# A change to a kernel

A Trainium2 kernel in Tile for eight cores. Each change is traced through the code before it is run; then its result is given, and at the end why.

## The inputs

From the reference program:

~~~python
kernel_name = 'mk_seq_postln_d2_jaxref_r4_4c2688'
~~~

The reference program's inputs, by name, type and shape, before any split over the cores:

~~~text
L0_attn_x: bfloat16 [2, 1024, 512]
L0_attn_Wk: bfloat16 [512, 512]
L0_attn_Wv: bfloat16 [512, 512]
L0_attn_Wr: bfloat16 [512, 512]
L0_attn_Wo: bfloat16 [512, 512]
L0_attn_time_decay: bfloat16 [16, 32]
L0_attn_time_first: bfloat16 [16, 32]
L0_ffn_SU_ug: bfloat16 [512]
L0_ffn_SU_dp: bfloat16 [2048]
L0_ffn_Wscale_ug: bfloat16 [4096]
L0_ffn_Wscale_dp: bfloat16 [512]
L0_ffn_W_up: bfloat16 [2048, 512]
L0_ffn_W_gate: bfloat16 [2048, 512]
L0_ffn_W_down: bfloat16 [512, 2048]
L1_attn_qkv_w: bfloat16 [1536, 512]
L1_attn_qkv_b: bfloat16 [1536]
L1_attn_out_w: bfloat16 [512, 512]
L1_attn_out_b: bfloat16 [512]
L1_ffn_router_w: bfloat16 [8, 512]
L1_ffn_shared_gate: bfloat16 [352, 512]
L1_ffn_shared_up: bfloat16 [352, 512]
L1_ffn_shared_down: bfloat16 [512, 352]
L1_ffn_w_gate: bfloat16 [8, 352, 512]
L1_ffn_w_up: bfloat16 [8, 352, 512]
L1_ffn_w_down: bfloat16 [8, 512, 352]
~~~

## The kernel

This version passes the check below. Parts that the changes do not touch are left out, as marked.

~~~python
import math
import ml_dtypes
import numpy as np
import concourse.bass as bass
from concourse import mybir
ALL = ("core_a", "core_b", "hbm")
GRP = [list(range(8))]
F32 = mybir.dt.float32
BF = mybir.dt.bfloat16
ACT = mybir.ActivationFunctionType
ALU = mybir.AluOpType
AX = mybir.AxisListType
BFNP = ml_dtypes.bfloat16
# ... lines 14 to 47 left out
def kernel(tc, ins, outs):
# ... lines 49 to 61 left out
    c_sel = nc.inline_tensor(sel.reshape(9, 3168).astype(BFNP), name="c_sel")
# ... lines 63 to 65 left out
    ):
        def T(shape, dt=BF, name=None):
            return sb.tile(shape, dt, name=name)
        cursor = {}
        def O_(region, shape, dt=BF, name=None, at=None):
            size = int(np.prod(shape[1:])) * (4 if dt == F32 else 2)
            size = (size + 31) // 32 * 32
            base = REGION[region] + (cursor.get(region, 0) if at is None else at)
            if at is None:
                cursor[region] = cursor.get(region, 0) + size
            return ov_pool.tile(shape, dt, name=name, offset=base)
        chain = []
        def bcast(dst, src, pattern, form):
            with tc.collective(replica_groups=GRP, shared_outs=[dst], sems=1, stream=len(chain)) as cc:
                (recv,) = cc.sems
                inc = cc.remote_dma_broadcast_einops(dst, src, remote_sem=recv, **{form: pattern})
                cc.wait_inc(recv, inc, acquire=[dst])
# ... lines 83 to 91 left out
        ld = nc.sync.dma_start
        idle = T([128, 512], BF, "idle")
        nc.vector.memset(idle[:], 0.0)
        tdff = T([128, 4], F32, "tdff")
# ... lines 96 to 98 left out
        ld(out=consts[:], in_=c_const[:, :])
        ident = consts[:, 0:128]
        had = consts[:, 128:384].rearrange("p (a b) -> p a b", a=2)
        tri_t = consts[:, 384:512]
        wkvr = O_("early", [128, 3, 512], BF, "wkvr")
        ld(out=wkvr[:, 0, :], in_=ins["L0_attn_Wk"][:, :])
        x_at = cursor["early"]
        x = O_("early", [128, 8, 512], BF, "x")
        xv = ins["L0_attn_x"][0].rearrange("(n p) h -> p n h", p=128)
        for n in range(2):
            ld(out=x[:, 2 * n : 2 * n + 2, :], in_=xv[:, 2 * n : 2 * n + 2, :])
        tdf = T([128, 2], BF, "tdf")
        ld(out=tdf[:, 0:1], in_=ins["L0_attn_time_decay"].rearrange("h (s o) -> (h s) o", o=1))
        ld(out=tdf[:, 1:2], in_=ins["L0_attn_time_first"].rearrange("h (s o) -> (h s) o", o=1))
        ld(out=wkvr[:, 1, :], in_=ins["L0_attn_Wv"][:, :])
        ld(out=wkvr[:, 2, :], in_=ins["L0_attn_Wr"][:, :])
        for n in range(2, 4):
            ld(out=x[:, 2 * n : 2 * n + 2, :], in_=xv[:, 2 * n : 2 * n + 2, :])
        wo_r = O_("early", [64, 512], BF, "wo_r")
        ld(out=wo_r[:], in_=ins["L0_attn_Wo"][:, :])
        gu_r = O_("early", [128, 2, 2, 512], BF, "gu_r")
        for g, k in enumerate(("L0_ffn_W_gate", "L0_ffn_W_up")):
            ld(out=gu_r[:, g, :, :], in_=ins[k].rearrange("(a p) h -> p a h", p=128))
        wd_r = O_("early", [64, 2048], BF, "wd_r")
        ld(out=wd_r[:], in_=ins["L0_ffn_W_down"][:, :])
        moe_r = O_("ffn", [88, 2, 4, 512], BF, "moe_r", at=48 * 1024)
        moe_h = O_("ext", [44, 2, 512], BF, "moe_h")
        for g, (wk, sk) in enumerate((("L1_ffn_w_gate", "L1_ffn_shared_gate"), ("L1_ffn_w_up", "L1_ffn_shared_up"))):
            ld(out=moe_r[:, g, :, :], in_=ins[wk][0].rearrange("(a p) h -> p a h", p=88))
            ld(out=moe_h[:, g, :], in_=ins[sk][:, :])
        qkv_r = O_("ext", [64, 3, 512], BF, "qkv_r")
        ld(
            out=qkv_r[:],
            in_=ins["L1_attn_qkv_w"].rearrange("(a p) h -> p a h", p=512)[bass.ds(pid * 64, 64), :, :],
        )
        md_r = O_("ext", [64, 8, 396], BF, "md_r")
        ld(out=md_r[:, :, 0:352], in_=ins["L1_ffn_w_down"].rearrange("e h i -> h e i"))
        ld(out=md_r[:, :, 352:396], in_=ins["L1_ffn_shared_down"].rearrange("h (e i) -> h e i", e=8))
        vecs = T([52, 128], BF, "vecs")
        ld(out=vecs[48:52, :], in_=ins["L0_ffn_SU_ug"].rearrange("(n p) -> n p", p=128))
        ld(out=vecs[0:32, :], in_=ins["L0_ffn_Wscale_ug"].rearrange("(n p) -> n p", p=128))
        ld(out=vecs[32:48, :], in_=ins["L0_ffn_SU_dp"].rearrange("(n p) -> n p", p=128))
        wsdp = T([64, 1], BF, "wsdp")
        ld(out=wsdp[:], in_=ins["L0_ffn_Wscale_dp"].rearrange("(n o) -> n o", o=1))
        ow_r = O_("ext", [64, 512], BF, "ow_r")
        ld(out=ow_r[:], in_=ins["L1_attn_out_w"][:, :])
        rt_r = T([8, 512], BF, "rt_r")
        ld(out=rt_r[:], in_=ins["L1_ffn_router_w"][:, :])
        xres = O_("early", [128, 2, 512], BF, "xres")
        ld(
            out=xres[:], in_=ins["L0_attn_x"][0, bass.ds((pid % 4) * 256, 256), :].rearrange("(t p) h -> p t h", p=128)
# ... lines 150 to 162 stand in the diff
        nc.gpsimd.memset(ones[:], 1.0)
        eps5 = T([128, 1], F32, "eps5")
        nc.gpsimd.memset(eps5[:], 1e-5)
        eps6 = T([128, 1], F32, "eps6")
        nc.gpsimd.memset(eps6[:], 1e-6)
        with tc.manual_schedule(engines=ORDERED), tc.psum_pool(name="psA", bufs=1) as psA:
            def bank(dt=F32, name="bk"):
                if dt == F32:
                    return psA.tile([128, 512], F32, name=name, tag="bk", bufs=8)
                return psA.tile([128, 1024], BF, name=name, tag="bk", bufs=8)
            def V_(out, in_):
                nc.vector.tensor_copy(out, in_)
            def A_(out, in_):
                nc.scalar.copy(out, in_)
            def keep_busy(dst, n):
                for _ in range(n):
                    nc.tensor.matmul(dst, idle[:, 0:128], idle[:], start=True, stop=True)
            keep_busy(bank(F32, "warm")[:], 7)
            wT = O_("early", [128, 3, 4, 128], BF, "wT")
            xT = O_("early", [128, 4, 1024], BF, "xT")
            rw = O_("early", [128, 2, 4, 256], BF, "rw")
            wt_s = O_("early", [128, 1024], F32, "wt_s")
            wv_s = O_("early", [128, 1024], F32, "wv_s")
            den = O_("early", [128, 1024], F32, "den")
            num = O_("early", [128, 1024], F32, "num")
            th = O_("early", [128, 1024], BF, "th")
            gu_s = O_("early", [128, 2, 2, 4, 128], BF, "gu_s")
            def prep_w(n, cp):
                pt = bank(BF, "ptw")
                for k in range(4):
                    nc.tensor.transpose(pt[:, k * 128 : (k + 1) * 128], wkvr[:, n, k * 128 : (k + 1) * 128], ident)
                cp(wT[:, n].rearrange("p k o -> p (k o)"), pt[:, 0:512])
            def prep_x(n0, cp):
                pt = bank(BF, "ptx")
                for j in range(2):
                    for k in range(4):
                        nc.tensor.transpose(
                            pt[:, (k * 2 + j) * 128 : (k * 2 + j + 1) * 128],
                            x[:, n0 + j, k * 128 : (k + 1) * 128],
                            ident,
# ... lines 203 to 208 left out
            def proj(half, n):
                sl = slice(half * 512, half * 512 + 512)
                pk = bank(F32, f"p{n}")
                for k in range(4):
                    nc.tensor.matmul(pk[:], wT[:, n, k, :], xT[:, k, sl], start=(k == 0), stop=(k == 3))
                if n == 0:
                    nc.scalar.activation(wt_s[:, sl], pk[:], ACT.Exp)
                if n == 2:
# ... lines 217 to 244 stand in the diff
            prep_x(0, V_)
            nc.scalar.activation(tdff[:, 2:3], tdf[:, 0:1], ACT.Exp)
            nc.scalar.activation(tdff[:, 0:1], tdff[:, 2:3], ACT.Exp, scale=-1.0)
            nc.scalar.activation(tdff[:, 1:2], tdf[:, 1:2], ACT.Exp)
            prep_x(2, A_)
            prep_w(1, V_)
            prep_w(2, V_)
            prep_x(4, V_)
            prep_x(6, A_)
            proj(0, 0)
            pv0 = proj(0, 1)
            proj(0, 2)
            mix(0, pv0)
            h4 = _hadamard(4)
            def gu_t(k, cp):
                pt = bank(BF, "ptgu")
                for g in range(2):
                    for hf in range(2):
                        c0 = (g * 2 + hf) * 128
                        nc.tensor.transpose(pt[:, c0 : c0 + 128], gu_r[:, g, hf, k * 128 : (k + 1) * 128], ident)
                cp(
                    gu_s[:, :, :, k, :].rearrange("p h g i -> p g h i"),
                    pt[:, 0:512].rearrange("p (g h i) -> p g h i", g=2, h=2),
                )
            proj(1, 0)
            wo_s = O_("early", [128, 4, 64], BF, "wo_s")
            pt = bank(BF, "ptwo")
            for k in range(4):
                nc.tensor.transpose(pt[:, k * 64 : (k + 1) * 64], wo_r[:, k * 128 : (k + 1) * 128], ident[0:64, 0:64])
# ... lines 274 to 303 stand in the diff
            su_ug = T([128, 4], F32, "su_ug")
            rtT = T([128, 4, 8], BF, "rtT")
            for k in range(4):
                nc.tensor.transpose(ptv[:, 64 + k * 8 : 72 + k * 8], rt_r[:, k * 128 : (k + 1) * 128], ident[0:8, 0:8])
            ptwd = bank(BF, "ptwd")
            for j in range(16):
                nc.tensor.transpose(ptwd[:, j * 64 : (j + 1) * 64], wd_r[:, j * 128 : (j + 1) * 128], ident[0:64, 0:64])
            ptq = bank(BF, "ptq")
            for k in range(4):
                for a in range(3):
                    c0 = k * 192 + a * 64
                    nc.tensor.transpose(ptq[:, c0 : c0 + 64], qkv_r[:, a, k * 128 : (k + 1) * 128], ident[0:64, 0:64])
                c0 = 768 + k * 64
                nc.tensor.transpose(ptq[:, c0 : c0 + 64], ow_r[:, k * 128 : (k + 1) * 128], ident[0:64, 0:64])
            ptm = {}
            for g in range(2):
                for kk in range(2):
                    pt = bank(BF, "ptm")
                    for k2 in range(2):
                        ks = slice((kk * 2 + k2) * 128, (kk * 2 + k2 + 1) * 128)
                        for a in range(4):
                            c0 = k2 * 400 + a * 88
                            nc.tensor.transpose(pt[:, c0 : c0 + 88], moe_r[:, g, a, ks], ident[0:88, 0:88])
                        c0 = k2 * 400 + 352
                        nc.tensor.transpose(pt[:, c0 : c0 + 44], moe_h[:, g, ks], ident[0:44, 0:44])
# ... lines 329 to 331 left out
            for part in range(2):
                pt = bank(BF, "ptmd")
                for j in range(16 if part == 0 else 9):
                    b = part * 16 + j
                    w = min(128, 3168 - b * 128)
                    nc.tensor.transpose(pt[0:w, j * 64 : (j + 1) * 64], mdf[:, b * 128 : b * 128 + w], ident[0:64, 0:64])
                ptmd.append(pt)
            A_(vT[:], ptv[:, 0:52])
            A_(su_ug[:], ptv[:, 48:52])
# ... lines 341 to 346 stand in the diff
            A_(wsB[:], pb[:, 0:64])
            qkv_s = T([128, 4, 192], BF, "qkv_s")
            ow_s = T([128, 4, 64], BF, "ow_s")
            A_(qkv_s[:].rearrange("p k i -> p (k i)"), ptq[:, 0:768])
            A_(ow_s[:].rearrange("p k o -> p (k o)"), ptq[:, 768:1024])
            mg_s = [T([128, 4, 396], BF, f"mg_s{g}") for g in range(2)]
            for g in range(2):
                for kk in range(2):
                    (A_, V_)[kk](
                        mg_s[g][:, 2 * kk : 2 * kk + 2, :],
# ... lines 357 to 395 stand in the diff
            def sm(dt=F32, name="sm"):
                if dt == F32:
                    return ps.tile([128, 512], F32, name=name, tag="sm", bufs=2)
                return ps.tile([128, 1024], BF, name=name, tag="sm", bufs=2)
            def accum(t, name):
                return ps.tile([128, 512], F32, name=name, tag=f"acc{t}", bufs=1)
# ... lines 402 to 407 left out
            def rstd_dve(mv):
                v, y0, a, y1 = mv[:, 4:5], mv[:, 5:6], mv[:, 6:7], mv[:, 7:8]
                nc.vector.tensor_scalar(v, mv[:, 1:2], 1e-5, 256.0, ALU.add, ALU.mult)
                nc.vector.tensor_scalar(
                    y0.bitcast(mybir.dt.int32), v.bitcast(mybir.dt.int32), -0.5, float(0x5F3759DF), ALU.mult, ALU.add
                )
                nc.vector.scalar_tensor_tensor(a, y0, v, y0, ALU.mult, ALU.mult)
                nc.vector.scalar_tensor_tensor(y1, a, 3.0, y0, ALU.subtract, ALU.mult)
                nc.vector.scalar_tensor_tensor(a, y1, v, y1, ALU.mult, ALU.mult)
                nc.vector.scalar_tensor_tensor(mv[:, 2:3], a, 12.0, y1, ALU.subtract, ALU.mult)
            def rstd_act(mv):
                nc.scalar.activation(mv[:, 4:5], mv[:, 1:2], ACT.Ln, bias=eps5[:])
                nc.scalar.activation(mv[:, 2:3], mv[:, 4:5], ACT.Exp, scale=-0.5)
            def ln_apply(mv, pre, dst_bf):
                nc.vector.tensor_scalar(dst_bf, pre, mv[:, 0:1], mv[:, 2:3], ALU.subtract, ALU.mult)
            def ln_f32(mv, pre, dst_f32):
                nc.vector.scalar_tensor_tensor(mv[:, 3:4], mv[:, 0:1], -1.0, mv[:, 2:3], ALU.mult, ALU.mult)
                nc.scalar.activation(dst_f32, pre, ACT.Identity, bias=mv[:, 3:4], scale=mv[:, 2:3])
            def xb_tile(name):
                return sb.tile([128, 512], BF, name=name, tag="xb", bufs=2)
            def transpose_tokens(src, name):
                dst = sb.tile([128, 4, 128], BF, name=name + "T", tag="xTt", bufs=4)
                pt = sm(BF, "pt" + name)
                for k in range(4):
                    nc.tensor.transpose(pt[:, k * 128 : (k + 1) * 128], src[:, k * 128 : (k + 1) * 128], ident)
                nc.vector.tensor_copy(dst[:].rearrange("p k j -> p (k j)"), pt[:, 0:512])
                return dst
            pre = [T([128, 512], F32, f"pre{t}") for t in range(2)]
            x1 = [T([128, 512], F32, f"x1_{t}") for t in range(2)]
            x2 = [T([128, 512], F32, f"x2_{t}") for t in range(2)]
# ... lines 438 to 440 left out
            def wo_mm(t):
                po = sm(F32, "po")
                nc.tensor.matmul(po[:], ident, xres[:, t, :], start=True, stop=False)
# ... lines 444 to 449 left out
            QKV = T([128, 4, 8, 192], BF, "QKV")
            OW = T([128, 8, 256], BF, "OW")
# ... lines 452 to 454 left out
            def ffn_up(t, j):
                if j == 0:
                    acc[t] = accum(t, f"acc{t}")
                pgu = big("pgu")
                sil = [sb.tile([128, 128], BF, name="sil", tag="sil", bufs=12) for m in range(4)]
                hT[t][j] = O_("ffn", [128, 4, 128], BF, f"hT{t}{j}", at=48 * 1024 + (t * 4 + j) * 1024)
# ... lines 461 to 472 left out
                for m in range(4):
                    hf, R = order[4 * j + m]
                    ia = 2 * R + hf
                    nc.scalar.activation(
                        sil[m][:], pgu[:, 0, m * 128 : (m + 1) * 128], ACT.Silu, scale=vT[:, 16 + ia : 17 + ia]
                    )
                for m in range(4):
                    hf, R = order[4 * j + m]
                    ia = 2 * R + hf
                    nc.vector.scalar_tensor_tensor(
                        hT[t][j][:, m, :],
                        pgu[:, 1, m * 128 : (m + 1) * 128],
                        wsu[:, ia : ia + 1],
                        sil[m][:],
                        ALU.mult,
                        ALU.mult,
# ... lines 489 to 493 left out
            def ffn_ln(t):
                nc.vector.tensor_tensor(pre[t][:], acc[t][:], x1[t][:], ALU.add)
                x2b = xb_tile("x2b")
                mv = ln_stats(pre[t][:])
                (rstd_dve, rstd_act)[t](mv)
                ln_apply(mv, pre[t][:], x2b[:])
# ... lines 500 to 528 stand in the diff
                signed = sb.tile([128, 4, 128], BF, name="x1sT", tag="xTt", bufs=4)
                pt = ps.tile([128, 1024], BF, name="ptx1", tag="acc0", bufs=1)
                for k in range(4):
                    nc.tensor.transpose(pt[:, k * 128 : (k + 1) * 128], src[:, k * 128 : (k + 1) * 128], ident)
                for k in range(4):
                    nc.vector.tensor_scalar(
                        signed[:, k, :], pt[:, k * 128 : (k + 1) * 128], su_ug[:, k : k + 1], None, ALU.mult
                    )
                return signed
            def had_mm(signed):
                ph = ps.tile([128, 512], F32, name="ph", tag="acc1", bufs=1)
                for a in range(4):
                    for a2 in range(4):
                        s = 0 if h4[a, a2] > 0 else 1
                        nc.tensor.matmul(
                            ph[:, a * 128 : (a + 1) * 128], had[:, s, :], signed[:, a2, :], start=(a2 == 0), stop=(a2 == 3)
                        )
                dst = sb.tile([128, 4, 128], BF, name="x1T", tag="xTt", bufs=4)
                nc.scalar.activation(
# ... lines 548 to 566 stand in the diff
            WD = O_("ffn", [128, 8, 1024], BF, "WD")
            bcast(WD[:], wd_s[:].rearrange("p a o -> p (a o)"), "R p f -> S p R f", "repeat")
            WDv = WD[:].rearrange("p r (a o) -> p a r o", a=16)
            bcast(QKV[:], qkv_s[:], "R p k i -> S p k R i", "repeat")
            bcast(OW[:], ow_s[:].rearrange("p k o -> p (k o)"), "R p f -> S p R f", "repeat")
            ffn_up(0, 1)
            MG = [O_("moe", [128, 4, 8, 396], BF, f"MG{g}") for g in range(2)]
            bcast(MG[0][:], mg_s[0][:], "R p k i -> S p k R i", "repeat")
# ... lines 575 to 578 left out
                ffn_down(0, j)
            x2b, mv0 = ffn_ln(0)
            ffn_up(1, 1)
            ffn_down(1, 0)
            x2T0 = transpose_tokens(x2b, "x2")
# ... lines 584 to 589 stand in the diff
            bcast(MG[1][:], mg_s[1][:], "R p k i -> S p k R i", "repeat")
            kT = [O_("late", [64, 8, 128], BF, f"kT{t}", at=t * 2048) for t in range(2)]
            def k_rows(t):
                for b in range(2):
                    nc.vector.tensor_copy(kT[t][:, b * 4 : b * 4 + 4, :], QKM[t][64:128, b * 4 : b * 4 + 4, 0:128])
            sc = 1.0 / math.sqrt(32.0)
# ... lines 596 to 600 left out
            for t in range(2):
                for n, bk in enumerate(BANKS[t]):
                    c = 0
                    for j, s0 in bk:
                        for s in range(s0, 4):
                            where[t][(j, s)] = (n, c)
                            c += 128
# ... lines 608 to 614 stand in the diff
                for j, s0 in BANKS[t][n]:
                    w = (4 - s0) * 128
                    for h in range(2):
                        hp = slice(h * 32, h * 32 + 32)
                        nc.tensor.matmul(
                            pss[:, h, c : c + w],
                            kT[j % 2][hp, b * 4 + j // 2, :],
                            QKM[t][hp, b * 4 + s0 : b * 4 + 4, 0:128],
                            start=True,
                            stop=True,
                            tile_position=(h * 32, 0),
                        )
# ... lines 627 to 641 stand in the diff
                    last = 2 * s + t
                    for j in range(last + 1):
                        n, c = where[t][(j, s)]
                        nc.tensor.matmul(
                            pv[:, s, h, 0:33],
                            P[n][:, h, c : c + 128],
# ... lines 648 to 651 left out
            def normalise(t, b, pvt):
                pv = pvt[:, 0:272].rearrange("p (s h d) -> p s h d", s=4, h=2)
                rec = sb.tile([128, 4, 2], F32, name="rec", tag="rec", bufs=2)
                nc.vector.reciprocal(rec[:], pv[:, :, :, 32])
# ... lines 656 to 658 left out
                nc.vector.scalar_tensor_tensor(in_rng[t][:, b * 8 : b * 8 + 8], recf, 1e25, in_lo[:], ALU.is_lt, ALU.mult)
                nc.vector.tensor_tensor(
                    o_s[t][:, b * 4 : b * 4 + 4, :, :],
                    pv[:, :, :, 0:32],
                    rec[:].unsqueeze(3).to_broadcast([128, 4, 2, 32]),
                    ALU.mult,
                )
            in_rng = [T([128, 16], BF, f"in_rng{t}") for t in range(2)]
            count = [T([1, 1], mybir.dt.int32, f"count{t}") for t in range(2)]
            def count_rows(t):
                pct = sm(F32, "pct")
                nc.tensor.matmul(pct[0:1, 0:16], ones[:, 0:1], in_rng[t][:], start=True, stop=True)
                with nc.allow_low_precision("a count up to 2048 is exact"):
                    nc.vector.tensor_reduce(count[t][:], pct[0:1, 0:16], AX.X, ALU.add)
            def exact_attention(t):
# ... lines 674 to 678 left out
                with tc.If(good < 2048):
                    L = 36 * 1024 + 512
                    neg = O_("late", [128, 2, 128], BF, f"neg{t}", at=L)
                    kA = O_("late", [64, 2, 4, 128], BF, f"kA{t}", at=L + 512)
                    qA = O_("late", [64, 512], BF, f"qA{t}", at=L + 2560)
                    Pj = O_("late", [128, 8, 512], BF, f"Pj{t}", at=L + 3584)
                    oA = O_("late", [33, 512], BF, f"oA{t}", at=L + 11776)
                    st = O_("late", [128, 8], F32, f"st{t}", at=L + 12800)
                    nm = O_("late", [128, 4], BF, f"nm{t}", at=L + 12832)
                    rc = O_("late", [128, 4], F32, f"rc{t}", at=L + 12864)
                    nc.vector.tensor_tensor(neg[:, 0, :], tri_t, ident, ALU.subtract)
                    nc.vector.tensor_scalar(neg[:, 0, :], neg[:, 0, :], -1e30, None, ALU.mult)
# ... lines 691 to 695 left out
                    for b in range(2):
                        for h in range(2):
# ... lines 698 to 719 left out
                            nc.vector.tensor_scalar(nm[:], st[:, 0:4], -1.0, None, ALU.mult)
                            pt = sm(BF, "ptn")
                            for s in range(4):
                                nc.tensor.transpose(pt[0:1, s * 128 : s * 128 + 128], nm[:, s : s + 1], ident)
# ... lines 724 to 730 left out
                            for j, s0 in js:
                                pss = accum(j % 2, "psk")
# ... lines 733 to 735 left out
                                if j % 2 == t:
                                    dg = pss[:, s0 * 128 : s0 * 128 + 128]
                                    nc.vector.tensor_tensor(dg, dg, neg[:, 1, :], ALU.add)
                                nc.scalar.activation(Pj[:, j, s0 * 128 : 512], pss[:, s0 * 128 : 512], ACT.Exp, scale=sc)
                            pv = sm(F32, "pvk")
                            for j, s0 in js:
                                nc.tensor.matmul(
                                    pv[0:33, s0 * 128 : 512],
# ... lines 744 to 748 left out
                            nc.vector.tensor_copy(oA[:], pv[0:33, :])
                            pt = sm(BF, "pto")
                            for s in range(4):
                                nc.tensor.transpose(pt[:, s * 34 : s * 34 + 33], oA[:, s * 128 : s * 128 + 128], ident[0:33, 0:33])
                            pv = pt[:, 0:136].rearrange("p (s d) -> p s d", s=4)
                            nc.vector.reciprocal(rc[:], pv[:, :, 32])
                            nc.vector.tensor_tensor(
                                o_s[t][:, b * 4 : b * 4 + 4, h, :],
                                pv[:, :, 0:32],
                                rc[:].unsqueeze(2).to_broadcast([128, 4, 32]),
                                ALU.mult,
                            )
            def o_exchange(t):
                bcast(O[t][:], o_s[t][:].rearrange("p s h d -> p s (h d)"), "R p S d -> S p R d", "rearrange")
            OWv = OW[:].rearrange("p r (k o) -> p k r o", k=4)
            x3 = x1
# ... lines 765 to 771 stand in the diff
            def out_ln(t, po2):
                nc.vector.tensor_tensor(pre[t][:], po2[:], x2[t][:], ALU.add)
                x3b = xb_tile("x3b")
                mv = ln_stats(pre[t][:])
# ... lines 776 to 784 stand in the diff
                plg = sm(F32, "plg")
                for k in range(4):
                    nc.tensor.matmul(plg[:, 0:8], x3T[t][:, k, :], rtT[:, k, :], start=(k == 0), stop=(k == 3))
                lg = sb.tile([128, 8], F32, name="lg", tag="lg", bufs=2)
                m8 = sb.tile([128, 8], F32, name="m8", tag="m8", bufs=2)
# ... lines 790 to 794 left out
                nc.vector.tensor_scalar(ex[:, 9:10], m8[:, 0:1], -1.0, None, ALU.mult)
                nc.scalar.activation(ex[:, 0:8], lg[:], ACT.Exp, bias=ex[:, 9:10], accum_out=ex[:, 8:9])
                nc.vector.reciprocal(ex[:, 8:9], ex[:, 8:9])
                nc.vector.scalar_tensor_tensor(mk[:], lg[:], m8[:, 1:2], ex[:, 0:8], ALU.is_ge, ALU.mult)
                nc.vector.tensor_scalar(comb[:], mk[:], ex[:, 8:9], None, ALU.mult)
                return comb
            def comb_rows(t, comb):
                pt = sm(BF, "ptc")
                nc.tensor.transpose(pt[0:8, 0:128], comb[:], ident)
                nc.vector.tensor_copy(combT[t][0:8, :], pt[0:8, 0:128])
            hE = [O_("late", [128, 26, 128], BF, f"hE{t}", at=4096 + t * 10240) for t in range(2)]
# ... lines 806 to 809 left out
            def moe_mm(t, j):
# ... lines 811 to 813 left out
                pgu = big("pge")
# ... lines 815 to 825 left out
                nc.scalar.activation(tg[0:w, 0:n], pgu[0:w, 0, 0:n], ACT.Tanh, scale=0.5)
                return bs, w, n, pgu, tg
            def moe_gate(t, j, state):
                bs, w, n, pgu, tg = state
                pc = sm(F32, "pc")
                for m, b in enumerate(bs):
                    nc.tensor.matmul(
                        pc[0:w, m * 128 : (m + 1) * 128], sel_t[:, b * 128 : b * 128 + w], combT[t][:], start=True, stop=True
                    )
                nc.vector.scalar_tensor_tensor(tg[0:w, 0:n], tg[0:w, 0:n], 1.0, pc[0:w, 0:n], ALU.add, ALU.mult)
                nc.vector.tensor_tensor(
# ... lines 837 to 839 left out
                    ALU.mult,
# ... lines 841 to 843 left out
            def moe_down(t, j):
                if j == 0:
                    accE[t] = accum(t, f"accE{t}")
# ... lines 847 to 850 left out
            def finish(t):
                nc.vector.scalar_tensor_tensor(pre[t][:], x3[t][:], 2.0, accE[t][:], ALU.mult, ALU.add)
# ... lines 853 to 857 left out
                for c in range(parts):
                    cs = slice(c * w, c * w + w)
                    ln_apply(mv, pre[t][:, cs], y[:, cs])
                    Y = O_("late", [128, 8, w], BF, f"Y{t}{c}", at=(20 * 1024 + 768, c * 4096)[t])
                    bcast(Y[:], y[:, cs], "R p f -> S p R f", "repeat")
                    for r in range(0, 8, 4):
                        nc.sync.dma_start(out=ov[t][:, r : r + 4, cs], in_=Y[:, r : r + 4, :])
# ... lines 865 to 872 stand in the diff
                        pvt[u] = accum(u % 2, "pvt")
                    value_rows(*units[u], Ps[u], pvt[u], s)
                if 3 in rows_:
# ... lines 876 to 890 stand in the diff
            k_rows(1)
            ln_f32(mv1, pre[1][:], x2[1][:])
            S_(0, 2)
            S_(0, 3)
            S_(1, 2)
            V_rows(0, (0, 1))
            S_(1, 3)
            V_rows(0, (2, 3))
            S_(2, 0)
            V_rows(1, (0, 1, 2))
            S_(2, 1)
            V_rows(1, (3,))
            S_(2, 2)
            count_rows(0)
            S_(2, 3)
            exact_attention(0)
            o_exchange(0)
            bcast(MD[1][:], md_s[:, 12:25, :].rearrange("p b o -> p (b o)"), "R p f -> S p R f", "repeat")
            S_(2, 4)
            S_(3, 0)
            V_rows(2, (0, 1))
            S_(3, 1)
            oT0 = transpose_tokens(O[0][:].rearrange("p r d -> p (r d)"), "O")
            V_rows(2, (2,))
            S_(3, 2)
            po2 = out_mm(0, oT0)
            V_rows(2, (3,))
            S_(3, 3)
            S_(3, 4)
            x3b, mv0 = out_ln(0, po2)
            ln_f32(mv0, pre[0][:], x3[0][:])
            V_rows(3, (0, 1))
# ... lines 923 to 934 stand in the diff
            moe_down(0, 0)
            oT1 = transpose_tokens(O[1][:].rearrange("p r d -> p (r d)"), "O")
            moe_up(0, 2)
            moe_down(0, 1)
            x3b1, mv1 = out_ln(1, out_mm(1, oT1))
# ... lines 940 to 957 left out
            nc.scalar.preload_act_table_set("natural_log_exp_and_others")
            moe_down(1, 6)
            finish(1)
~~~

## The check

Each version is built for the chip and then run in the instruction-level simulator with its race detector on. The run must end, and the outputs must be finite and agree with the reference within bounds. A version can fail by a data race, a semaphore race, a deadlock, NaN or inf, wrong values, a read of memory that it has not written, or a refusal by the build. The simulator fills memory that was never written with NaN and refuses most reads of bytes that still belong to an earlier tile. Tile gives a tile its slot at its first write; tiles of one tag take their slots in the order in which the code first writes them, while other ready work may be reordered; a deadlock over slots is found when the kernel is built.

## Change 1, to the kernel above

~~~diff
--- before.py
+++ after.py
@@ -150,13 +150,15 @@
         )
         rope = T([128, 256], F32, "rope")
         ld(out=rope[:], in_=c_rope[:, bass.ds((pid % 4) * 256, 256)])
-        rows = T([1, 1024], BF, "rows")
-        ld(out=rows[:, 0:512], in_=ins["L1_attn_qkv_b"][1024:1536].rearrange("(o n) -> o n", o=1))
-        ld(out=rows[:, 512:1024], in_=ins["L1_attn_out_b"].rearrange("(o n) -> o n", o=1))
-        brow = T([1, 8, 2, 64], BF, "brow")
+        rows = T([128, 1024], BF, "rows")
+        nc.gpsimd.memset(rows[:], 0.0)
+        ld(out=rows[0:1, 0:512], in_=ins["L1_attn_qkv_b"][1024:1536].rearrange("(o n) -> o n", o=1))
+        ld(out=rows[0:1, 512:1024], in_=ins["L1_attn_out_b"].rearrange("(o n) -> o n", o=1))
+        brow = T([128, 8, 2, 64], BF, "brow")
+        nc.gpsimd.memset(brow[:], 0.0)
         for a in range(2):
             ld(
-                out=brow[:, :, a, :],
+                out=brow[0:1, :, a, :],
                 in_=ins["L1_attn_qkv_b"][a * 512 : a * 512 + 512].rearrange("(o s d) -> o s d", o=1, s=8),
             )
         ones = T([128, 128], BF, "ones")
@@ -217,28 +219,32 @@
                     nc.scalar.activation(th[:, sl], pk[:], ACT.Tanh, scale=0.5)
                 return pk
             def mix(half, pv):
+                mixb_den(half)
                 mixa(half, pv)
-                mixb(half)
+                mixb_num(half)
             def mixa(half, pv):
+                sl = slice(half * 512, half * 512 + 512)
+                nc.vector.tensor_tensor(wv_s[:, sl], wt_s[:, sl], pv[:], ALU.mult)
+            def mixb_den(half):
                 sl = slice(half * 512, half * 512 + 512)
                 nc.vector.tensor_scalar(wt_s[:, sl], wt_s[:, sl], em10, e10, ALU.max, ALU.min)
                 if half == 0:
                     nc.vector.tensor_scalar(wt_s[:, 0:1], wt_s[:, 0:1], tdff[:, 1:2], None, ALU.mult)
-                nc.vector.tensor_tensor(wv_s[:, sl], wt_s[:, sl], pv[:], ALU.mult)
-            def mixb(half):
+                dec = tdff[:, 0:1].to_broadcast([128, 512])
+                i0 = 0.0 if half == 0 else den[:, 511:512]
+                nc.vector.tensor_tensor_scan(den[:, sl], dec, wt_s[:, sl], i0, ALU.mult, ALU.add)
+            def mixb_num(half):
                 sl = slice(half * 512, half * 512 + 512)
                 dec = tdff[:, 0:1].to_broadcast([128, 512])
-                i0 = 0.0 if half == 0 else den[:, 511:512]
                 i1 = 0.0 if half == 0 else num[:, 511:512]
-                nc.vector.tensor_tensor_scan(den[:, sl], dec, wt_s[:, sl], i0, ALU.mult, ALU.add)
                 nc.vector.tensor_tensor_scan(num[:, sl], dec, wv_s[:, sl], i1, ALU.mult, ALU.add)
             def inv(half):
                 sl = slice(half * 512, half * 512 + 512)
-                nc.scalar.activation(wt_s[:, sl], den[:, sl], ACT.Ln, bias=eps6[:])
-                nc.scalar.activation(wt_s[:, sl], wt_s[:, sl], ACT.Exp, scale=-1.0)
+                nc.scalar.activation(den[:, sl], den[:, sl], ACT.Ln, bias=eps6[:])
+                nc.scalar.activation(den[:, sl], den[:, sl], ACT.Exp, scale=-1.0)
             def gated(half):
                 sl = slice(half * 512, half * 512 + 512)
-                nc.vector.tensor_tensor(wv_s[:, sl], num[:, sl], wt_s[:, sl], ALU.mult)
+                nc.vector.tensor_tensor(wv_s[:, sl], num[:, sl], den[:, sl], ALU.mult)
                 nc.vector.scalar_tensor_tensor(rv[:, sl], th[:, sl], 1.0, wv_s[:, sl], ALU.add, ALU.mult)
                 nc.vector.tensor_copy(rv2[:, sl], rv[:, sl])
             prep_w(0, V_)
@@ -274,30 +280,25 @@
             nc.scalar.activation(wo_s[:].rearrange("p k o -> p (k o)"), pt[:, 0:256], ACT.Copy, scale=0.5)
             WO = O_("early", [128, 8, 256], BF, "WO")
             bcast(WO[:], wo_s[:].rearrange("p k o -> p (k o)"), "R p f -> S p R f", "repeat")
-            pv1 = proj(1, 1)
-            gu_t(0, A_)
-            gu_t(1, A_)
-            mixa(1, pv1)
-            gu_t(2, V_)
-            gu_t(3, V_)
             proj(1, 2)
             nc.scalar.preload_act_table_set("natural_log_exp_and_others")
+            pv1 = proj(1, 1)
+            mixb_den(1)
+            mixa(1, pv1)
+            mixb_num(1)
             inv(0)
-            wsf = T([64, 1], F32, "wsf")
-            nc.vector.tensor_scalar(wsf[:], wsdp[:], 1.0 / math.sqrt(2048.0), None, ALU.mult)
-            diag = T([64, 64], F32, "diag")
-            nc.vector.tensor_scalar(diag[:], ident[0:64, 0:64], wsf[:, 0:1], None, ALU.mult)
-            onesf = T([64, 128], F32, "onesf")
-            nc.gpsimd.memset(onesf[:], 1.0)
-            mixb(1)
+            inv(1)
+            gu_t(0, V_)
+            gu_t(1, V_)
             gated(0)
-            inv(1)
             gated(1)
             RWD = O_("early", [128, 8, 256], BF, "RWD")
             bcast(RWD[:], rw[:].rearrange("p a q f -> p (a q) f"), "R p S f -> S p R f", "rearrange")
             GU = [O_("ffn", [128, 8, 1024], BF, f"GU{hf}") for hf in range(2)]
             for hf in range(2):
                 bcast(GU[hf][:], gu_s[:, hf].rearrange("p g k i -> p (g k i)"), "R p f -> S p R f", "repeat")
+            gu_t(2, A_)
+            gu_t(3, A_)
             ptv = bank(BF, "ptv")
             nc.tensor.transpose(ptv[:, 0:52], vecs[0:52, :], ident[0:52, 0:52])
             vT = T([128, 52], F32, "vT")
@@ -341,6 +342,12 @@
             A_(rtT[:].rearrange("p k e -> p (k e)"), ptv[:, 64:96])
             wdT = O_("early", [128, 1024], BF, "wdT")
             A_(wdT[:], ptwd[:])
+            wsf = T([64, 1], F32, "wsf")
+            nc.vector.tensor_scalar(wsf[:], wsdp[:], 1.0 / math.sqrt(2048.0), None, ALU.mult)
+            diag = T([64, 64], F32, "diag")
+            nc.vector.tensor_scalar(diag[:], ident[0:64, 0:64], wsf[:, 0:1], None, ALU.mult)
+            onesf = T([64, 128], F32, "onesf")
+            nc.gpsimd.memset(onesf[:], 1.0)
             pb = bank(F32, "pb")
             nc.tensor.matmul(pb[:, 0:64], onesf[:], diag[:], start=True, stop=True)
             wsB = T([128, 64], F32, "wsB")
@@ -357,39 +364,11 @@
                         ptm[g, kk][:, 0:800].rearrange("p (k i) -> p k i", k=2)[:, :, 0:396],
                     )
             keep_busy(bank(F32, "warm")[:], 5)
-            wdv = wdT[:].rearrange("p (ah f) -> p ah f", ah=4)
-            bt0 = O_("early", [128, 16, 64], F32, "bt0", at=x_at)
-            bt1 = O_("early", [128, 16, 64], F32, "bt1", at=x_at + 4096)
-            for ap in range(2):
-                pd = bank(F32, "pd")
-                for u in range(2):
-                    for a2 in range(4):
-                        s = 0 if h4[ap * 2 + u, a2] > 0 else 1
-                        nc.tensor.matmul(
-                            pd[:, u * 256 : (u + 1) * 256], had[:, s, :], wdv[:, a2, :], start=(a2 == 0), stop=(a2 == 3)
-                        )
-                nc.vector.tensor_tensor(
-                    bt0[:, ap * 8 : ap * 8 + 8, :],
-                    pd[:].rearrange("p (j o) -> p j o", o=64),
-                    wsB[:].unsqueeze(1).to_broadcast([128, 8, 64]),
-                    ALU.mult,
-                )
             md_s = T([128, 25, 64], BF, "md_s")
             nc.gpsimd.memset(md_s[:, 24, :], 0.0)
             A_(md_s[:, 0:16, :].rearrange("p b o -> p (b o)"), ptmd[0][:])
             A_(md_s[:, 16:24, :].rearrange("p b o -> p (b o)"), ptmd[1][:, 0:512])
             A_(md_s[0:96, 24, :], ptmd[1][0:96, 512:576])
-            wd_s = O_("early", [128, 16, 64], BF, "wd_s")
-            def wd_stage(s, cur, nxt):
-                d = 1 << s
-                cv = cur[:].rearrange("p (n two d) o -> p n two d o", two=2, d=d)
-                nv = nxt[:].rearrange("p (n two d) o -> p n two d o", two=2, d=d)
-                nc.vector.tensor_tensor(nv[:, :, 0], cv[:, :, 0], cv[:, :, 1], ALU.add)
-                nc.gpsimd.tensor_tensor(nv[:, :, 1], cv[:, :, 0], cv[:, :, 1], ALU.subtract)
-            wd_stage(0, bt0, bt1)
-            wd_stage(1, bt1, wd_s)
-            wsu = T([128, 16], F32, "wsu")
-            nc.vector.tensor_tensor(wsu[:], vT[:, 0:16], vT[:, 32:48], ALU.mult)
         with tc.manual_schedule(engines=ORDERED), tc.psum_pool(name="psB", bufs=1, reuse_waits="tile") as ps:
             def big(name="big"):
                 return ps.tile([128, 2, 512], F32, name=name, tag="big", bufs=2)
@@ -500,29 +479,38 @@
                 return x2b, mv
             QKM = [O_("msg", [128, 8, 196], BF, f"QKM{t}") for t in range(2)]
             qk_s = [O_("msg", [128, 8, 196], BF, f"qk_s{t}") for t in range(2)]
+            qkv_ps = [None, None]
+            def qkv_bias(t):
+                pq, pvp = big("pq"), accum(t, "pvp")
+                for S in range(8):
+                    nc.tensor.matmul(
+                        pq[:, S // 4, (S % 4) * 128 : (S % 4 + 1) * 128],
+                        brow[:, S].rearrange("o a d -> o (a d)"),
+                        ones[:],
+                        start=True,
+                        stop=False,
+                    )
+                nc.tensor.matmul(pvp[:], ones[:], rows[:, 0:512], start=True, stop=False)
+                qkv_ps[t] = (pq, pvp)
             def qkv(t, x2T):
                 v34 = qk_s[t][:, :, 128:196].rearrange("p s (h d) -> p s h d", h=2)
                 nc.gpsimd.memset(qk_s[t][:, :, 128:196], 1.0)
+                pq, pvp = qkv_ps[t]
                 for half in range(2):
-                    pq = sm(F32, "pq")
                     for s4 in range(4):
                         S = half * 4 + s4
-                        dst = pq[:, s4 * 128 : (s4 + 1) * 128]
+                        dst = pq[:, half, s4 * 128 : (s4 + 1) * 128]
                         for k in range(4):
-                            nc.tensor.matmul(dst, QKV[:, k, S, 0:128], x2T[:, k, :], start=(k == 0), stop=False)
-                        nc.tensor.matmul(
-                            dst, brow[:, S].rearrange("o a d -> o (a d)"), ones[0:1, :], start=False, stop=True
-                        )
+                            nc.tensor.matmul(dst, QKV[:, k, S, 0:128], x2T[:, k, :], start=False, stop=(k == 3))
                     nc.vector.tensor_tensor(
                         qk_s[t][:, half * 4 : half * 4 + 4, 0:128],
-                        pq[:].rearrange("p (s f) -> p s f", s=4),
+                        pq[:, half].rearrange("p (s f) -> p s f", s=4),
                         rope[:, t * 128 : (t + 1) * 128].unsqueeze(1).to_broadcast([128, 4, 128]),
                         ALU.mult,
                     )
-                pvp = accum(t, "pvp")
-                for k in range(4):
-                    nc.tensor.matmul(pvp[:], x2T[:, k, :], QKV[:, k, :, 128:192], start=(k == 0), stop=False)
-                nc.tensor.matmul(pvp[:], ones[0:1, :], rows[:, 0:512], start=False, stop=True)
+                    if half == 0:
+                        for k in range(4):
+                            nc.tensor.matmul(pvp[:], x2T[:, k, :], QKV[:, k, :, 128:192], start=False, stop=(k == 3))
                 nc.scalar.copy(v34[:, :, :, 0:32], pvp[:].rearrange("p (s h d) -> p s h d", s=8, h=2))
                 bcast(QKM[t][:], qk_s[t][:], "R p S f -> S p R f", "rearrange")
             def had_t(src):
@@ -548,19 +536,53 @@
                     dst[:].rearrange("p k j -> p (k j)"), ph[:], ACT.Copy, scale=1.0 / math.sqrt(512.0)
                 )
                 return dst
+            wdv = wdT[:].rearrange("p (ah f) -> p ah f", ah=4)
+            bt0 = O_("early", [128, 16, 64], F32, "bt0", at=x_at)
+            bt1 = O_("early", [128, 16, 64], F32, "bt1", at=x_at + 4096)
+            pdt = []
+            def wd_mm():
+              pdt.append(big("pd"))
+              for ap in range(2):
+                for u in range(2):
+                    for a2 in range(4):
+                        s = 0 if h4[ap * 2 + u, a2] > 0 else 1
+                        nc.tensor.matmul(
+                            pdt[0][:, ap, u * 256 : (u + 1) * 256], had[:, s, :], wdv[:, a2, :], start=(a2 == 0), stop=(a2 == 3)
+                        )
+            def wd_scale(ap):
+                nc.vector.tensor_tensor(
+                    bt0[:, ap * 8 : ap * 8 + 8, :],
+                    pdt[0][:, ap].rearrange("p (j o) -> p j o", o=64),
+                    wsB[:].unsqueeze(1).to_broadcast([128, 8, 64]),
+                    ALU.mult,
+                )
+            wd_s = O_("early", [128, 16, 64], BF, "wd_s")
+            def wd_stage(s, cur, nxt):
+                d = 1 << s
+                cv = cur[:].rearrange("p (n two d) o -> p n two d o", two=2, d=d)
+                nv = nxt[:].rearrange("p (n two d) o -> p n two d o", two=2, d=d)
+                nc.vector.tensor_tensor(nv[:, :, 0], cv[:, :, 0], cv[:, :, 1], ALU.add)
+                nc.gpsimd.tensor_tensor(nv[:, :, 1], cv[:, :, 0], cv[:, :, 1], ALU.subtract)
             po0, po1 = wo_mm(0), wo_mm(1)
+            wd_mm()
             x1b0, x1b1 = xb_tile("x1b"), xb_tile("x1b")
             mv0 = ln_stats(po0[:])
             rstd_act(mv0)
             mv1 = ln_stats(po1[:])
             rstd_act(mv1)
             ln_apply(mv0, po0[:], x1b0[:])
+            wsu = T([128, 16], F32, "wsu")
+            nc.vector.tensor_tensor(wsu[:], vT[:, 0:16], vT[:, 32:48], ALU.mult)
             sg0 = had_t(x1b0)
             ln_apply(mv1, po1[:], x1b1[:])
+            wd_scale(0)
             nc.scalar.preload_act_table_set("silu_and_others")
             x1T[0] = had_mm(sg0)
             ln_f32(mv0, po0[:], x1[0][:])
             sg1 = had_t(x1b1)
+            wd_scale(1)
+            wd_stage(0, bt0, bt1)
+            wd_stage(1, bt1, wd_s)
             ffn_up(0, 0)
             x1T[1] = had_mm(sg1)
             ln_f32(mv1, po1[:], x1[1][:])
@@ -584,6 +606,7 @@
             ln_f32(mv0, pre[0][:], x2[0][:])
             ffn_up(1, 2)
             ffn_down(1, 1)
+            qkv_bias(0)
             qkv(0, x2T0)
             ffn_up(1, 3)
             ffn_down(1, 2)
@@ -608,7 +631,16 @@
                     assert c == 512
             o_s = [O_("late", [128, 8, 2, 32], BF, f"o_s{t}", at=24 * 1024 + t * 1024) for t in range(2)]
             O = [O_("late", [128, 8, 64], BF, f"O{t}", at=26 * 1024 + t * 1024) for t in range(2)]
-            def score_tile(t, b, n, P):
+            def mask_tile(t, n, Pn):
+                if t == 0 and n == 1:
+                    diag = Pn[:].rearrange("p h (c f) -> p h c f", f=128)[:, :, 0:4:3, :]
+                    nc.vector.tensor_tensor(
+                        diag, diag, tri_t.unsqueeze(1).unsqueeze(1).to_broadcast([128, 2, 2, 128]), ALU.mult
+                    )
+                elif n < 3 + t:
+                    diag = Pn[:, :, 0:128]
+                    nc.vector.tensor_tensor(diag, diag, tri_t.unsqueeze(1).to_broadcast([128, 2, 128]), ALU.mult)
+            def score_tile(t, b, n, P, mask=True):
                 u = t * 2 + b
                 pss = big("pss")
                 c = 0
@@ -627,15 +659,9 @@
                     c += w
                 Pn = O_("late", [128, 2, 512], BF, f"P{u}{n}", at=4096 + (u % 2) * 10240 + n * 2048)
                 nc.scalar.activation(Pn[:], pss[:], ACT.Exp, scale=sc)
-                if t == 0 and n == 1:
-                    diag = Pn[:].rearrange("p h (c f) -> p h c f", f=128)[:, :, 0:4:3, :]
-                    nc.vector.tensor_tensor(
-                        diag, diag, tri_t.unsqueeze(1).unsqueeze(1).to_broadcast([128, 2, 2, 128]), ALU.mult
-                    )
-                elif n < 3 + t:
-                    diag = Pn[:, :, 0:128]
-                    nc.vector.tensor_tensor(diag, diag, tri_t.unsqueeze(1).to_broadcast([128, 2, 128]), ALU.mult)
                 P.append(Pn)
+                if mask:
+                    mask_tile(t, n, Pn)
             def value_rows(t, b, P, pvt, s):
                 pv = pvt[:, 0:272].rearrange("p (s h d) -> p s h d", s=4, h=2)
                 for h in range(2):
@@ -765,7 +791,7 @@
             x3T = [None, None]
             def out_mm(t, oT):
                 po2 = sm(F32, "po2")
-                nc.tensor.matmul(po2[:], ones[0:1, :], rows[:, 512:1024], start=True, stop=False)
+                nc.tensor.matmul(po2[:], ones[:], rows[:, 512:1024], start=True, stop=False)
                 for k in range(4):
                     nc.tensor.matmul(po2[:], oT[:, k, :], OWv[:, k], start=False, stop=(k == 3))
                 return po2
@@ -776,9 +802,10 @@
                 (rstd_act, rstd_dve)[t](mv)
                 ln_apply(mv, pre[t][:], x3b[:])
                 return x3b, mv
-            sel_t = O_("late", [9, 3168], BF, "sel_t", at=30 * 1024)
-            ld(out=sel_t[:], in_=c_sel[:, :])
-            combT = [T([9, 128], BF, f"combT{t}") for t in range(2)]
+            sel_t = O_("late", [128, 3168], BF, "sel_t", at=30 * 1024)
+            nc.gpsimd.memset(sel_t[:], 0.0)
+            ld(out=sel_t[0:9, :], in_=c_sel[:, :])
+            combT = [T([128, 128], BF, f"combT{t}") for t in range(2)]
             for t in range(2):
                 nc.gpsimd.memset(combT[t][:], 1.0)
             def router(t):
@@ -865,8 +892,10 @@
             units = [(0, 0), (0, 1), (1, 0), (1, 1)]
             Ps = [[] for _ in units]
             pvt = [None] * 4
-            def S_(u, n):
-                score_tile(*units[u], n, Ps[u])
+            def S_(u, n, mask=True):
+                score_tile(*units[u], n, Ps[u], mask)
+            def M_(u, n):
+                mask_tile(units[u][0], n, Ps[u][n])
             def V_rows(u, rows_):
                 for s in rows_:
                     if s == 0:
@@ -876,15 +905,19 @@
                     normalise(*units[u], pvt[u])
             k_rows(0)
             nc.scalar.preload_act_table_set("natural_log_exp_and_others")
-            S_(0, 0)
+            S_(0, 0, False)
+            keep_busy(sm(F32, "warm")[:], 3)
             ffn_down(1, 3)
             x2b1, mv1 = ffn_ln(1)
-            S_(0, 1)
-            S_(1, 0)
-            warm = sm(F32, "warm")
-            for _ in range(5):
-                nc.tensor.matmul(warm[:], idle[:, 0:128], idle[:], start=True, stop=True)
+            M_(0, 0)
+            S_(0, 1, False)
+            S_(1, 0, False)
+            qkv_bias(1)
+            keep_busy(sm(F32, "warm")[:], 5)
             x2T1 = transpose_tokens(x2b1, "x2")
+            M_(0, 1)
+            M_(1, 0)
+            keep_busy(sm(F32, "warm")[:], 2)
             qkv(1, x2T1)
             S_(1, 1)
             bcast(MD[0][:], md_s[:, 0:12, :].rearrange("p b o -> p (b o)"), "R p f -> S p R f", "repeat")
@@ -923,12 +956,12 @@
             x3T[0] = transpose_tokens(x3b, "x3")
             comb0 = router(0)
             V_rows(3, (2, 3))
+            nc.scalar.preload_act_table_set("exp_and_others")
             st0 = moe_mm(0, 0)
             count_rows(1)
             comb_rows(0, comb0)
             exact_attention(1)
             o_exchange(1)
-            nc.scalar.preload_act_table_set("exp_and_others")
             st1 = moe_mm(0, 1)
             moe_gate(0, 0, st0)
             moe_gate(0, 1, st1)
~~~

### Trace

1. Hunks in order.
- `rows`, `brow` grow to 128 partitions, with gpsimd memsets and loads into partition 0.
- `mix` splits into `mixb_den`, `mixa` and `mixb_num`; `inv` works in place on `den`; `gated` reads `den`.
- Second half: `proj(1, 2)` before `proj(1, 1)`; `gu_t(0..1)` before the `GU` broadcasts, `gu_t(2..3)` after them.
- `wsf`, `diag`, `onesf` move down to `pb`.
- The Hadamard of W_down leaves psA: `wd_mm` takes one "big" tile in psB; `wd_scale`, `wd_stage` and `wsu` follow.
- `qkv_bias(t)` opens `pq` (big, two banks) and `pvp` (tag acc0/acc1); `qkv` continues with `start=False`.
- `mask_tile` is split from `score_tile`.
- `out_mm` uses full `ones`; `sel_t`, `combT` grow to 128 partitions.
- The tail adds `M_`, `qkv_bias(1)` and warm matmuls in "sm"; a table preload moves up.

2. Widened bias rows. `nc.gpsimd.memset(rows[:], 0.0)` writes all 128 partitions, then the loads fill partition 0. `ones[:]` transposed times `rows` sums 128 partitions, of which 127 are zero, giving row 0 on every output partition. `brow[:, S]` as stationary has 2*64 = 128 columns and partition 0 holds the data. `ones` is [128, 128] and memset to 1.0. Operands are SBUF bf16 and legal; bytes are written before they are read.

3. Mix chain. Does the in-place `den` lose the carry? `mixb_den(1)` reads `den[:, 511:512]`; `inv(0)` overwrites `den[:, 0:512]`. The new order is `mixb_den(1)`, `mixa(1, pv1)`, `mixb_num(1)`, `inv(0)`, so the carry is read first and the overwrite is a tracked write-after-read. `mixa` runs after the clip and after the column 0 scaling inside `mixb_den(0)`, as before. `num` uses only `num[:, 511:512]`. The values are unchanged.

4. The `gu_s` order. Who writes every byte the broadcast reads? `gu_s` is [128, 2, 2, 4, 128], with dims p, hf, g, k, i. The only writer printed is `cp(gu_s[:, :, :, k, :]...)` in `gu_t(k)`. The order after the change is:
- `gu_t(0, V_)`, `gu_t(1, V_)`: k = 0 and 1 written;
- `gated(0)`, `gated(1)`, `RWD` and its broadcast;
- `bcast(GU[hf][:], gu_s[:, hf].rearrange("p g k i -> p (g k i)"), ...)` for hf = 0, 1;
- `gu_t(2, A_)`, `gu_t(3, A_)`.

For hf = 0 the source is 2*4*128 = 1024 columns per partition. With g = 0, columns 0 to 255 are written and 256 to 511 are not; with g = 1, columns 512 to 767 are written and 768 to 1023 are not. The hf = 1 source is the same. Half of each message is therefore unwritten in program order.

5. Could anything reorder the later writes ahead of the broadcast? Dependencies come from program order: here the broadcast reads `gu_s` and `gu_t(2)` writes it later, a write-after-read, so the writes are held behind the broadcast rather than pulled in front. Could an earlier tile have put finite data there? `gu_s` is allotted by the advancing cursor of "early" (no `at`), so it has its own span in that region, and no printed line writes those bytes before the broadcast. The region bases are in left-out lines, but bytes of another tile would be no better. The broadcast reads memory that was never written, on every core and every schedule; afterwards `GU` would carry NaN into the gate and up products.

6. The `qkv_bias` groups. In bank 0 of `pq`, S = 0, 1, 2, 3 each issue `start=True, stop=False` on 128 columns. The Trainium skill's page "PSUM — Partial Sum Buffer" states that such a matmul clears the written bits over the whole 2 KiB bank in the quadrants written, not only over its own columns. After S = 3, only columns 384 to 511 have bits set; the bits of 0 to 383 are clear although the data is there. Then `qkv` issues `start=False` at k = 0 for S = 0: bits clear, so it overwrites and the bias is lost. k = 1..3 add. S = 3 keeps its bias. Bank 1 goes the same way: S = 4, 5, 6 lose it, S = 7 keeps it. On a chip this is a second fault, of wrong q and k values, if the drawn bias is not zero; the input values are not printed. `pvp` is one group in its bank and is sound.

7. PSUM slots in psB. "sm" 2 banks, "big" 2*2 banks, acc0 and acc1 one each: 8. `wd_mm` takes one big; `wd_scale(0)` and `wd_scale(1)` read it before `ffn_up(0, 0)` in the text. `qkv_bias(0)` takes big and acc0, after `ffn_ln(0)` read `acc[0]`; `qkv(0)` follows at once. `qkv_bias(1)` takes big and acc1 after `ffn_ln(1)`; no other big is asked for until `qkv(1, x2T1)` has been issued. Warm "sm" tiles have no reader and free themselves. No slot cycle is visible.

8. Moved W_down work. `bt0`, `bt1` sit at `x_at` over `x`, whose readers are the psA transposes, issued earlier. `wd_stage` finishes writing `wd_s` before `bcast(WD[:], ...)`. `wsu` is written before `ffn_up(0, 0)` reads `wsu[:, ia : ia + 1]`. GpSimd touches only SBUF here. This move stands.

9. Masks and tail. `M_(0, 0)`, `M_(0, 1)`, `M_(1, 0)` each come after their `S_` and before `V_rows(0, ...)` and `V_rows(1, ...)`; other `S_` calls mask by default. `sel_t` ends at 30720 + 6336 = 37056, below the 37376 of `L`. Rows 9 to 127 are zeroed, so ones in the wide `combT` contribute nothing. The earlier "exp_and_others" preload affects cost, not the functions asked for.

10. Weighing. The first fault met is in stage psA: the two `GU` broadcasts read k = 2, 3 of `gu_s` before anything writes them, certain on every schedule. The cleared bits in `pq` come later. The forecast is a failure by reading never-written memory; NaN would be its consequence.

Verdict before the run: it reads memory that it has not written, or goes out of bounds (chance of passing: 3 in 100).

### Result

The version read memory that it had not written, or went out of bounds.

~~~text
concourse.bass_interp.WorkerFailure: Worker process crashed during simulation: 1 (exit code 1), 2 (exit code 1), 3 (exit code 1), 6 (exit code 1), 7 (exit code 1)
Worker 1 raised RuntimeError: Attempt to read data for sbuf tensor gu_s_193 (id: 38) accessed memory that's partially uninitialized
(The other workers' errors are in this exception's `raised`, and on stderr.)
~~~

## Trying a fix

Steps 4 and 5 found it: worker 1's tensor `gu_s_193` (id 38) is `gu_s`, "partially uninitialized" for k = 2 and 3. Both `gu_t` calls must precede the `GU` loop. Step 6's lost biases are mended too: zero each `pq` bank once, then only accumulate.

~~~diff
--- before.py
+++ after.py
@@ -296,8 +296,8 @@
             bcast(RWD[:], rw[:].rearrange("p a q f -> p (a q) f"), "R p S f -> S p R f", "rearrange")
             GU = [O_("ffn", [128, 8, 1024], BF, f"GU{hf}") for hf in range(2)]
+            gu_t(2, A_)
+            gu_t(3, A_)
             for hf in range(2):
                 bcast(GU[hf][:], gu_s[:, hf].rearrange("p g k i -> p (g k i)"), "R p f -> S p R f", "repeat")
-            gu_t(2, A_)
-            gu_t(3, A_)
             ptv = bank(BF, "ptv")
             nc.tensor.transpose(ptv[:, 0:52], vecs[0:52, :], ident[0:52, 0:52])
@@ -483,4 +483,6 @@
             def qkv_bias(t):
                 pq, pvp = big("pq"), accum(t, "pvp")
+                for half in range(2):
+                    nc.tensor.matmul(pq[:, half], idle[:, 0:128], idle[:], start=True, stop=False)
                 for S in range(8):
                     nc.tensor.matmul(
@@ -488,5 +490,5 @@
                         brow[:, S].rearrange("o a d -> o (a d)"),
                         ones[:],
-                        start=True,
+                        start=False,
                         stop=False,
                     )
~~~

All four `gu_t` calls now write `gu_s` before either `GU` broadcast reads it. TensorE keeps its order and no slot is added. In `pq`, `idle` writes zeros and sets the bits of all 512 columns of each bank, so every bias and projection matmul adds. Two more matmuls per `qkv_bias` need no space. What remains is a hidden fault in left-out lines or in the long reordered tail. Chance of passing: 85 in 100.

The patched version stopped with an error in the simulator.

~~~text
concourse.bass_interp.WorkerFailure: Worker process crashed during simulation: 1 (exit code 1), 2 (exit code 1), 3 (exit code 1), 4 (exit code 1), 5 (exit code 1), 6 (exit code 1), 7 (exit code 1), 8 (exit code 1)
Worker 1 raised RuntimeError: I-1063: start=False matmul into pq_1045 outside an open accumulation group in that PSUM bank (none started, already stopped, or the data belongs to another group): missing start=True?
(The other workers' errors are in this exception's `raised`, and on stderr.)
~~~

### A second try, on top of the first

The unwritten `gu_s` read no longer shows, but the patch fell short in `pq`. It opened one group over each bank, while `qkv` kept a stop per slice. At S = 0 the matmul with k = 3 has `stop=(k == 3)` and closes the bank's group; S = 1, k = 0 is then a `start=False` matmul with nothing open. The names fit, if one counter serves tiles and instructions: `pq_1045`, `pvp` 1046, two zeroing matmuls to 1048, eight bias matmuls to 1056, the `pvp` bias 1057, the memset 1058, S = 0 to 1062, then I-1063. So the bias matmuls were accepted. Each bank needs one stop, on its last matmul, at s4 = 3 and k = 3. Restarting per slice would lose the biases again. `pvp` already has one start and one stop.

~~~diff
--- before.py
+++ after.py
@@ -504,5 +504,7 @@
                         dst = pq[:, half, s4 * 128 : (s4 + 1) * 128]
                         for k in range(4):
-                            nc.tensor.matmul(dst, QKV[:, k, S, 0:128], x2T[:, k, :], start=False, stop=(k == 3))
+                            nc.tensor.matmul(
+                                dst, QKV[:, k, S, 0:128], x2T[:, k, :], start=False, stop=(s4 == 3 and k == 3)
+                            )
                     nc.vector.tensor_tensor(
                         qk_s[t][:, half * 4 : half * 4 + 4, 0:128],
~~~

Per bank the group now runs from the zeroing matmul through 4 bias and 16 projection matmuls, and stops on the last, just before the vector engine reads that half. The two halves lie in different banks, and `pvp` in a third, so no other start falls inside an open group. No slot, operand or order changes. The risk left is a fault further on, in the masks, the tail or left-out lines, that this error kept from showing. Chance of passing: 86 in 100.

The patched version passed the check.

The run confirms the patched version in the simulator; it was not run on a chip. It cures the order of the `gu_s` writes at its source. The second try only satisfies the simulator's group check: by the PSUM page a stop has no observable effect on a chip, so there the matmuls of the first try would give the same sums. It gives up broadcasting `GU` before `gu_t(2, A_)` and `gu_t(3, A_)`, and adds two zeroing matmuls per `qkv_bias`. "What remains is a hidden fault in left-out lines or in the long reordered tail" was false: the next fault lay in the printed `stop=(k == 3)` of `qkv`. The zeroing was not tested alone.

## Why change 1 failed

The deciding rule comes from the language: dependencies follow the order of the code, so a write placed after a read waits for that read and cannot supply it. Before the change, all four `gu_t` calls preceded the `GU` loop.

The second error has its own rule, shown by the simulator's message: to pass the simulator's group check, a `start=False` matmul needs an open accumulation group in its bank. One group over a bank therefore takes one start, before every slice, and one stop, on the last matmul. Before the change each slice was a closed group, its four products and its bias issued together, so neither a later start nor an early stop could reach it. The line `stop=(k == 3)` after a `start=False` is the change's own; the first try put it inside one group per bank, where the stop of S = 0 came too early. On the chip, by the PSUM page, a start clears the bits of the whole bank in the quadrants written.

A chip would be harmed by the first fault (not run): by the code, the pushes would send whatever bytes lay there as half of the gate and up weights.

The trace in hindsight. Steps 4 and 5 decided the first failure, by listing the k slices written before the broadcasts and closing off a rescue by reordering. Step 5 left the region bases open as unseen lines; the message settles that the bytes counted as uninitialized.

No run tested the eight starts of step 6, since the first try replaced them. Their cleared bits follow from the PSUM page. What the check would have made of them stays open. Step 6 looked only at the starts and did not check the stops of `qkv`. In one group per bank those stops are wrong for the simulator, which the first try did not follow into `qkv`.

To carry over. When a change moves the staging of a buffer's slices around a broadcast that sends the whole buffer, list every slice the broadcast reads and find its writer earlier in the code; a writer placed later is held behind the read. When a repair merges accumulation groups, move their stops along with their starts.
